# A change to a kernel

A Trainium2 kernel in raw Bass. Each change is traced through the code before it is run; then its result is given, and at the end why.

## The inputs

From the reference program:

~~~python
kernel_name = 'mk_perceiver_d2_seqx_r8_e2c65c'
~~~

The reference program's inputs, by name, type and shape:

~~~text
x: float32 [4, 128, 128]
ctx_1024: float32 [4, 2048, 128]
L0_xattn_Wq: float32 [128, 128]
L0_xattn_bq: float32 [128]
L0_xattn_Wk: float32 [128, 128]
L0_xattn_bk: float32 [128]
L0_xattn_Wv: float32 [128, 128]
L0_xattn_bv: float32 [128]
L0_xattn_Wo: float32 [128, 128]
L0_xattn_bo: float32 [128]
L0_attn_W_in: float32 [128, 512]
L0_attn_conv_w: float32 [256, 1, 4]
L0_attn_conv_b: float32 [256]
L0_attn_W_x: float32 [256, 40]
L0_attn_W_dt: float32 [8, 256]
L0_attn_b_dt: float32 [256]
L0_attn_A_log: float32 [256, 16]
L0_attn_D: float32 [256]
L0_attn_W_out: float32 [256, 128]
L0_ffn_w_gate: float32 [512, 128]
L0_ffn_w_up: float32 [512, 128]
L0_ffn_w_down: float32 [128, 512]
L1_xattn_Wg: float32 [128, 128]
L1_xattn_bg: float32 [128]
L1_xattn_Wo: float32 [128, 128]
L1_xattn_bo: float32 [128]
L1_attn_w_qkv: float32 [384, 128]
L1_attn_w_proj: float32 [128, 128]
L1_attn_b_proj: float32 [128]
L1_attn_rel_bias_table: float32 [32, 16]
L1_ffn_W1: float32 [512, 128]
L1_ffn_b1: float32 [512]
L1_ffn_W2: float32 [128, 512]
L1_ffn_b2: float32 [128]
~~~

## The kernel

This version passes the check below. Parts that the changes do not touch are left out, as marked.

~~~python
from contextlib import ExitStack
import concourse.bass as bass
from concourse import mybir
ALU = mybir.AluOpType
ACT = mybir.ActivationFunctionType
F32 = mybir.dt.float32
BF16 = mybir.dt.bfloat16
AX = mybir.AxisListType.X
P = 128
NB = 4
D = 128
T = NB * P
NH, HD = 16, 8
HG = 4
NG = NH // HG
KEYS = 2048
NC = KEYS // P
DH = 2
NS = 16
DTR = 8
CONV = 4
INNER = 512
IC = INNER // P
NDA = 4
# ... lines 25 to 33 left out
EARLY = [("x", T), ("ident", P), ("wqT", D), ("wkT", D), ("wvT", D)]
COLS = [("bq", 1), ("bk", 1), ("bv", 1), ("head_mask", HG), ("conv_b", DH), ("b_dt", DH), ("d_skip", DH),
        ("a_log", DH * NS), ("b1", IC), ("bg", 1), ("one_hot", BC), ("woT", D), ("head_rows", D)]
LATE = [("w_in", 4 * P), ("w_x", DH * DBC), ("w_dt", DH * P), ("w_out", DH * D), ("w_gateT", INNER),
        ("w_upT", INNER), ("w_downT", INNER), ("w1T", INNER), ("w2T", INNER), ("wgT", D), ("wo1", D),
        ("wqkvT", 3 * D), ("w_projT", D), ("bias_table", NH), ("bias_hot", 2 * P)]
ROWS = ["bo0", "bo1", "b_proj", "b2"]
LAG = 2
INVERSE, INVERSE_T, VALUES, SCALE, PROJECT, ADD, RSTD, NORM, TURN = 6, 7, 8, 9, 10, 11, 11, 12, 13
def due(t, stage):
    b = (t - stage) // NG
    return b if (t - stage) % NG == 0 and 0 <= b < NB else None
STEPS = NG * (NB - 1) + TURN + 1, 4 * NB
# ... lines 47 to 56 stand in the diff
        out[name] = (at, at + width)
        at += width
    return out, at
def two_layers(nc, early, cols, late, rows, ctx_T, taps, ctx, out):
    st = ExitStack()
    with st:
        def sb(name, shape, dt=F32):
            return st.enter_context(nc.sbuf_tensor(name, shape, dt))
        def sem(name):
# ... lines 66 to 75 left out
        def C(name, i=0, n=1):
            return cols_sb[:, co[name][0] + i:co[name][0] + i + n]
        def L(name):
            return late_sb[:, la[name][0]:la[name][1]]
        def row(name):
            return rows_sb[:, ROWS.index(name), :]
        ident = E("ident")
# ... lines 83 to 113 left out
        def turn(branch, shape, dt=F32, at=None):
# ... lines 115 to 118 left out
            at = used.get(branch, 0) if at is None else at
            used[branch] = at + words
            assert used[branch] <= REGION, (branch, used[branch])
            flat = region[:, at:at + words]
# ... lines 123 to 129 left out
        wz = turn("heads", [2, HG, NG, HG, HD], at=used["ssm"])
# ... lines 131 to 137 left out
        w_tap = turn("ssm", [CONV, DH * P])
        xn_pad = turn("ssm", [NB, CONV - 1 + P])
        used["ssm"] = loop_at + 4 * T
        sp = turn("ssm", [DH, 3, T])
        bc_rest = turn("ssm", [T])
        dt_low = turn("ssm", [T])
        state = turn("ssm", [3, T], at=loop_at)
        c_sb = turn("ssm", [2, T])
        read = turn("ssm", [3, T])
        skip = turn("skip", [DH, P], at=loop_at + 12 * T)
        y2 = turn("ssm", [DH, T])
# ... lines 149 to 158 stand in the diff
        wq = [sb(f"wq_{n}", [P, INNER], BF16) for n in w_names]
        w_pair = sb("w_pair", [2, 1])
        w_diag = sb("w_diag", [2, 2])
        q_abs = sb("q_abs", [P, NB])
        q_step = sb("q_step", [P, NB])
        q_inv = sb("q_inv", [P, NB])
        q_mul = sb("q_mul", [P, NB])
        q_gate = sb("q_gate", [P, NB])
        q_up = sb("q_up", [P, NB])
# ... lines 168 to 206 left out
        bank = [st.enter_context(nc.psum_tensor(f"bank{i}", [P, 512], F32)) for i in range(8)]
# ... lines 208 to 215 left out
        def sums_bank(v):
            return bank[2 if v == 2 * NB - 1 else 7]
        def turned_xn(n, b):
            at = bank[[7 - b % 2 * 4, 6 if b else 7, 5 + b % 2, 7 if b == 3 else b][n]]
            return at[:, 3 * P:4 * P] if n == 1 else at[:, b * P:b * P + P]
        def turned_xq(b):
            return bank[0 if b % 2 else 7][:, 0:P // 2].bitcast(BF16)
        def kv_bank(v, i):
# ... lines 224 to 230 stand in the diff
            bc_hi bc_parts dt_sb dt_ps sp_abs sp_exp dt_base delta delta_rest du du_rest read_last skip a_neg pads k_pads b_ps c_ps c_sb
            decay drive drive_pe b_tok_ps b_tok duT duT_sb du_B state read y y2 out_ps q_mul q_rnd h_mul h_rnd xq q_gate xqT xqT_sb gate_ps up_ps silu
            hid hq hqT hqT_sb down g_ps g_sb g_scores c_gate_ps c_gate row_max shift p2 p2T p2T_sb mix mix_sb
            fin ext ext_ps ext_row rng z_inv z_out xnT_all xq8 hid_ps hid_sb h_round h_clip h_q h_q_last down8""".split()
        S = {n: sem("s_" + n) for n in names}
        ctx_T_in = [sem(f"s_ctx_T_in{b}") for b in range(NB)]
        ctx_T_rest_in = sem("s_ctx_T_rest_in")
        ctx_in = [sem(f"s_ctx_in{b}") for b in range(NB)]
        def done(ins, name):
            return ins.then_inc(S[name], 1)
        block = st.enter_context(nc.Block())
        @block.sync
        def _(sp_):
            sp_.dma_start(early_sb[:, :], early).then_inc(S["early_in"], 16)
            for half, here in ((slice(0, NC // 2), ctx_T_in[0]), (slice(NC // 2, NC), ctx_T_rest_in)):
                sp_.dma_start(ctx_T_sb[:, 0, half, :], ctx_T[0][:, half, :]).then_inc(here, 16)
            sp_.dma_start(cols_sb[:, :], cols).then_inc(S["cols_in"], 16)
            for b in range(1, NB):
                sp_.dma_start(ctx_T_sb[:, b, :, :], ctx_T[b]).then_inc(ctx_T_in[b], 16)
            sp_.dma_start(rows_sb[:, :, :].rearrange("p r d -> p (r d)"),
# ... lines 251 to 256 stand in the diff
            sp_.wait_ge(S["state"], 2)
            skewed = bass.AP(bias_dram, 0, [[P * (REL + 2), NH], [REL + 2, P], [1, REL]])
            sp_.dma_start(skewed, bias_vec[:, None, 0:REL].to_broadcast([NH, P, REL])).then_inc(S["bias_out"], 16)
            sp_.wait_ge(S["bias_out"], 16)
            sp_.wait_ge(S["x_ready"], 3 * NB)
            by_query = bass.AP(bias_dram, P - 1, [[REL + 1, P], [P * (REL + 2), NH], [1, P]])
            sp_.dma_start(rel_bias[:, :, :], by_query).then_inc(S["bias_in"], 16)
            for b in (0, 2):
                sp_.wait_ge(S["x_ready"], 5 * NB + b + 1)
                sp_.dma_start(out[b], X[6][:, b, :]).then_inc(S["stored"], 16)
            sp_.wait_ge(S["stored"], 16 * NB)
        @block.gpsimd
        def _(pool):
# ... lines 270 to 274 left out
            done(pool.memset(ones[:, :], 1.0), "ones_set")
            link(pool.memset(wz[:, :, :, :, :, :].rearrange("p i j g k d -> p (i j g k d)"), 0.0))
            done(pool.memset(v_heads[:, :, :, :, :, :].rearrange("p b j g k d -> p (b j g k d)"), 0.0), "pads")
            done(pool.memset(xn_pad[:, :, 0:CONV - 1], 0.0), "pads")
            done(pool.memset(decay[:, :, 0:T:P], 0.0), "pads")
            pool.wait_ge(S["early_in"], 16)
            for i, name in enumerate(("wkT", "wvT")):
# ... lines 282 to 284 left out
            def add_bias(i, name):
                pool.wait_ge(S["rows_in"], 16)
                if i:
                    pool.wait_ge(S["x_ready"], NB * i)
                else:
                    pool.wait_ge(S["early_in"], 16)
                done(pool.tensor_tensor(xb[:, :, :], X[i], row(name)[:, None, :].to_broadcast([P, NB, D]), ALU.add),
                     "xb_ready")
            add_bias(0, "bo0")
            pool.wait_ge(S["late_in"], 16)
            pool.wait_ge(S["taps_in"], 16)
            for j in range(CONV):
                done(pool.tensor_tensor(w_tap[:, j, :], L("w_in")[:, 0:DH * P], w_tap[:, j, :], ALU.mult), "w_tap")
            pool.wait_ge(S["w_scaled"], 1)
            def quantise_weight(i):
# ... lines 300 to 302 left out
                link(pool.tensor_scalar(w_tmp[:, :], L(w_names[i]), w_inv[:, i:i + 1], ROUND, ALU.mult, ALU.add))
                link(pool.tensor_scalar(w_tmp[:, :], w_tmp[:, :], ROUND + top_q, ROUND - top_q, ALU.min, ALU.max))
                done(pool.tensor_scalar(wq[i][:, :], w_tmp[:, :], -ROUND, 1.0, ALU.add, ALU.mult), "w_quant")
# ... lines 306 to 309 left out
            done(pool.tensor_tensor(delta[:, 1, :], du[:, 1, :], sp[:, 1, 1, :], ALU.add), "delta_rest")
            pool.wait_ge(S["delta_rest"], 1)
            pool.wait_ge(S["u"], DH * len(SSM_GROUPS))
            done(pool.tensor_tensor(du[:, 1, :], delta[:, 1, :], u[:, 1, :], ALU.mult), "du_rest")
            for k in range(NS * DH - 1):
# ... lines 315 to 319 left out
                done(pool.tensor_tensor(read[:, k % 3, :], state[:, k % 3, :], c_sb[:, n % 2, :], ALU.mult), "read")
# ... lines 321 to 326 left out
        def _(act):
            steps = [0]
            def link(ins):
                done(ins, "act_step")
                steps[0] += 1
                act.wait_ge(S["act_step"], steps[0])
            def rsqrt_var(i, b):
                act.wait_ge(S["ln_mv"], NB * i + b + 1)
                link(act.activation(lnv[:, b:b + 1], mv[:, b, 1:2], ACT.Ln, bias=eps_col[:, :]))
                done(act.activation(rstd[:, b:b + 1], lnv[:, b:b + 1], ACT.Exp, scale=-0.5), "ln_rstd")
            def copy_xn_T(n, b):
                act.wait_ge(S["xnT"], NB * n + b + 1)
                dst = xn_pad[:, b, CONV - 1:] if n == 1 else xn_T[:, b * P:b * P + P]
                if n == 1:
                    act.wait_ge(S["pads"], 2)
                done(act.activation(dst, turned_xn(n, b), ACT.Copy), "xnT_sb")
            def keys(v):
                act.wait_ge(S["kv_ps"], 2 * v + 2 if v else 1)
                act.wait_ge(S["k_pads"], 1)
                for g in range(NG):
                    rows = slice(32 * g, 32 * g + 32)
                    ins = act.activation(k_groups[rows, g, v * P:v * P + P], bank[6][rows, 0:P], ACT.Identity,
                                         bias=C("bk")[rows, :])
                    if v == 0 and g < NG - 1:
                        done(ins, "k_first")
                done(ins, "k_sb")
            def values(v):
                act.wait_ge(S["kv_ps"], 2 * v + 2)
                done(act.activation(v_T[:, :], kv_bank(v, 1)[:, P:2 * P], ACT.Identity, bias=C("bv")), "vT_sb")
# ... lines 356 to 371 stand in the diff
            def heads_out(v):
                act.wait_ge(S["pv"], v + 1)
                if v >= 1:
                    act.wait_ge(S["attn"], v)
                done(act.activation(o_T[:, :], bank[5][:, 0:P], ACT.Copy), "o_sb")
            def self_keys(b):
                act.wait_ge(S["kv_ps"], 2 * NB + 1 + b // (NB - 1))
                for g in range(NG):
                    rows = slice(32 * g, 32 * g + 32)
                    ins = act.activation(k_groups[rows, g, b * P:b * P + P], bank[6][rows, b * P:b * P + P], ACT.Copy)
                done(ins, "k_sb")
            def attention(ph):
                for t in range(STEPS[ph]):
                    if ph == 0 and t % NG == 3 and t // NG + 1 < NB:
                        keys(t // NG + 1)
                    if t < 4 * NB:
# ... lines 388 to 394 left out
                        src = bank[t % 3][:, :].rearrange("p (h k) -> p h k", h=HG) if ph == 0 else neg_biased[:, t % 3]
                        for j in range(HG):
                            h = HG * g + j
                            ins = act.activation(probs[:, w % 4, j, :], src[:, j, :], ACT.Exp,
                                                 bias=neg_max[:, w % 4, j:j + 1], scale=1.0 if ph == 0 else -1.0,
# ... lines 400 to 418 left out
            act.wait_ge(S["early_in"], 16)
            act.wait_ge(S["eps_set"], 1)
# ... lines 421 to 426 left out
            act.wait_ge(S["cols_in"], 16)
            keys(0)
            copy_xn_T(0, 2)
            copy_xn_T(0, 3)
            done(act.activation(one_hot_b[:, :], C("one_hot", 0, BC), ACT.Copy), "consts")
            done(act.activation(ident_b[:, :], ident, ACT.Copy), "consts")
            done(act.activation(ident_255[:, :], ident[0:2 * IC, 0:2 * IC], ACT.Copy, scale=INV255), "consts")
            a_rates = a_neg[:, :, :].rearrange("p a n -> p (a n)")
            link(act.activation(a_rates, C("a_log", 0, DH * NS), ACT.Exp))
            done(act.activation(a_rates, a_rates, ACT.Copy, scale=-1.0), "a_neg")
            attention(0)
# ... lines 438 to 445 stand in the diff
            act.wait_ge(S["dbc_ps"], 1)
            done(act.activation(dt_low[96:96 + DTR, :], bank[6][96:96 + DTR, :], ACT.Copy), "dt_sb")
            done(act.activation(bc_parts[:, :], bank[6][0:3 * BC, :], ACT.Copy), "bc_hi")
            act.preload_act_table_set("natural_log_exp_and_others")
            for hf in range(DH):
                act.wait_ge(S["dt_ps"], hf + 1)
                done(act.activation(sp[:, hf, 0, :], bank[4 + hf][:, :], ACT.Abs, bias=C("b_dt", hf)), "sp_abs")
            for hf in range(DH):
                act.wait_ge(S["sp_abs"], hf + 1)
                link(act.activation(sp[:, hf, 2, :], sp[:, hf, 0, :], ACT.Exp, scale=-1.0))
                done(act.activation(sp[:, hf, 1, :], sp[:, hf, 2, :], ACT.Ln, bias=1.0), "sp_exp")
# ... lines 457 to 477 left out
            for k in range(NS * DH):
# ... lines 479 to 485 left out
                dst = decay[:, k % NDA, :].rearrange("p (b t) -> p b t", b=NB)[:, :, 1:]
                src = delta[:, hf, :].rearrange("p (b t) -> p b t", b=NB)[:, :, 1:]
                done(act.activation(dst, src, ACT.Exp, scale=a_neg[:, hf, n:n + 1]), "decay")
# ... lines 489 to 500 left out
            for b in range(NB):
                act.wait_ge(S["q_mul"], b // 2 + 1)
                done(act.activation(q_rnd[:, b, :], xn[:, b, :], ACT.Identity, scale=q_mul[:, b:b + 1],
                                    bias=round_col[:, :]), "q_rnd")
# ... lines 505 to 507 left out
            def silu(b):
                act.wait_ge(S["q_gate"], 1)
                act.wait_ge(S["gate_ps"], b + 1)
                done(act.activation(sw[:, b, :], bank[1 + b % 2][:, :], ACT.Silu, scale=q_gate[:, b:b + 1]), "silu")
            def round_hidden(b):
                act.wait_ge(S["h_mul"], b // 2 + 1)
                done(act.activation(h_rnd[:, b, :], hid[:, b, :], ACT.Identity, scale=h_mul[:, b:b + 1],
                                    bias=round_col[:, :]), "h_rnd")
# ... lines 516 to 557 left out
            for b in range(NB):
                act.wait_ge(S["shift"], b + 1)
                for g in range(4):
# ... lines 561 to 564 left out
                    done(act.activation(p2[:, b % 2, g, :], bank[g][:, :], ACT.Exp, bias=shift[:, b:b + 1],
# ... lines 566 to 583 left out
            for c in range(IC):
                act.wait_ge(S["hid_ps"], c + 1)
                done(act.activation(h_T[:, c, :], bank[c][:, :], ACT.Gelu, scale=zs[:, 0, 5:6],
                                    bias=C("b1", c)), "hid_sb")
            act.wait_ge(S["z_inv"], 2)
            for c in range(IC - 1):
                done(act.activation(h_r1[:, c, :], h_T[:, c, :], ACT.Identity, scale=zs[:, 1, 1:2], bias=round_col[:, :]),
                     "h_round")
            act.wait_ge(S["h_clip"], 1)
            done(act.activation(h_q[:, IC - 1, :], h_r2[:, IC - 1, :], ACT.Identity, bias=neg_round[:, :]), "h_q_last")
            for b in (1, 3):
                act.wait_ge(S["x_ready"], 5 * NB + b + 1)
                act.dma_start(out[b], X[6][:, b, :]).then_inc(S["stored"], 16)
        @block.vector
        def _(dve):
            steps = [0]
            def link(ins):
                done(ins, "dve_step")
                steps[0] += 1
                dve.wait_ge(S["dve_step"], steps[0])
            def mark(ins):
                done(ins, "dve_step")
                steps[0] += 1
                return steps[0]
            def after(step):
                dve.wait_ge(S["dve_step"], step)
# ... lines 610 to 614 left out
            def normed(i, b):
                dve.wait_ge(S["ln_rstd"], NB * i + b + 1)
                done(dve.tensor_scalar(xn[:, b, :], X[i][:, b, :], mv[:, b, 0:1], rstd[:, b:b + 1],
                                       ALU.subtract, ALU.mult), "xn")
            def place_values(b, src):
                src = src.rearrange("p (g j d) -> p g j d", g=NG, j=HG)
                for j in range(HG):
                    ins = dve.tensor_copy(v_heads[:, b, j, :, j, :], src[:, :, j, :])
                return ins
            def keys_values(v):
                dve.wait_ge(S["v_tok_ps"], v + 1)
                done(place_values(v, v_tok_at(v)), "v_sb")
            def reduce_weight(i):
                dve.wait_ge(S["late_in"], 16)
                done(dve.tensor_reduce(w_red[:, i:i + 1], L(w_names[i]), AX, ALU.add if i < 3 else ALU.max,
                                       apply_absolute_value=True), "w_red")
# ... lines 631 to 636 stand in the diff
            def weight_inverses():
                dve.wait_ge(S["w_all"], 1)
                link(dve.tensor_scalar(w_scale[:, 3:5], bank[6][:, 8:10], INV127, 1e-8, ALU.mult, ALU.max))
                done(dve.reciprocal(w_inv[:, :], w_scale[:, :]), "w_scaled")
            def queries(ph, b):
                dve.wait_ge(S["q_ps"], (2 if b else 1) if ph == 0 else 3 + b // (NB - 1))
                dve.wait_ge(S["cols_in"], 16)
                cols = slice(b * P, b * P + P)
                for j in range(HG):
                    if ph == 0:
                        ins = dve.tensor_scalar(q_heads[:, j, cols], bank[5][:, cols], C("bq"), C("head_mask", j),
                                                ALU.add, ALU.mult)
                    else:
                        ins = dve.tensor_scalar(q_heads[:, j, cols], bank[5][:, cols], C("head_mask", j), None,
                                                ALU.mult)
# ... lines 652 to 658 left out
            def scaled(v):
# ... lines 660 to 663 left out
                done(dve.tensor_tensor(attn_T[:, v % 2, :], o_T[:, :], sums_bank(v)[:, P:2 * P], ALU.mult), "attn")
            def inverse(v):
                dve.wait_ge(S["probs"], 4 * v + 4)
                if v >= 2:
                    dve.wait_ge(S["invT_ps"], v - 1)
                done(dve.reciprocal(inv_sum[:, v % 2, :], row_sum[:, v % 2, :]), "inv_sum")
            def inverse_turned(v):
                dve.wait_ge(S["invT_ps"], v + 1)
                if v >= 1:
                    dve.wait_ge(S["spread_ps"], v)
                done(dve.tensor_copy(inv_T[:, :], sums_bank(v)[0:NH, 0:P]), "invT_sb")
            def token_extremes(b):
# ... lines 676 to 681 stand in the diff
                    if t < 4 * NB:
                        w = ph * 16 + t
                        b, g = t // NG, t % NG
                        if ph == 0 and t == 3:
                            dve.wait_ge(S["pads"], 1)
                            keys_values(0)
                        dve.wait_ge(S["scores"], w + 1)
                        src = bank[t % 3][:, :].rearrange("p (h k) -> p h k", h=HG)
                        if ph == 0:
                            if w >= 4:
                                dve.wait_ge(S["probs"], w - 3)
                            done(dve.tensor_reduce(neg_max[:, w % 4, :], src, AX, ALU.max, negate=True), "neg_max")
                        else:
                            dve.wait_ge(S["bias_in"], 16)
                            dve.wait_ge(S["probs"], w - 2)
                            for j in range(HG):
                                ins = dve.tensor_tensor_reduce(neg_biased[:, t % 3, j, :], src[:, j, :],
                                                               rel_bias[:, HG * g + j, :], -1.0, HIGHEST,
                                                               ALU.add, ALU.min, neg_max[:, w % 4, j:j + 1])
# ... lines 701 to 713 left out
                    if due(t, ADD) is not None:
# ... lines 715 to 718 left out
                        done(dve.tensor_tensor(X[i_out][:, b, :], bank[5][:, 2 * P:3 * P], xb[:, b, :], ALU.add),
# ... lines 720 to 726 left out
                        inverse(ph * NB + due(t, INVERSE))
                    if due(t, INVERSE_T) is not None:
                        inverse_turned(ph * NB + due(t, INVERSE_T))
                    if ph == 0 and t % NG == 0 and 0 < t // NG < NB:
                        keys_values(t // NG)
                    if ph == 0 and WEIGHTS <= t < WEIGHTS + 5:
                        reduce_weight(t - WEIGHTS)
                    if ph == 0 and t == WEIGHTS + 5:
# ... lines 735 to 740 stand in the diff
                dve.wait_ge(S["ext_ps"], 2 * i + 2)
                link(dve.tensor_reduce(rng[:, i, :], bank[7][:, 256:256 + 2 * IC].rearrange("p (m c) -> p m c", m=2),
                                       AX, ALU.max))
            def affine_step(i):
                z = zs[:, i, :]
                link(dve.tensor_scalar(z[:, 0:1], rng[:, i, 0:1], rng[:, i, 1:2], 1e-8, ALU.add, ALU.max))
                done(dve.reciprocal(z[:, 1:2], z[:, 0:1]), "z_inv")
                dve.wait_ge(S["z_inv"], i + 1)
            def affine_bounds(i, w):
                z = zs[:, i, :]
                at = mark(dve.tensor_scalar(z[:, 7:8], rng[:, i, 1:2], z[:, 1:2], 255.0, ALU.mult, ALU.mult))
                done(dve.tensor_tensor(z[:, 5:6], z[:, 0:1], w_scale[:, w:w + 1], ALU.mult), "z_out")
                after(at)
                link(dve.tensor_scalar(z[:, 2:3], z[:, 7:8], ROUND, ROUND, ALU.add, ALU.max))
                link(dve.tensor_scalar(z[:, 6:7], z[:, 2:3], ROUND + 255.0, -1.0, ALU.min, ALU.mult))
                mark(dve.tensor_scalar(z[:, 3:4], z[:, 6:7], 2.0 * ROUND, None, ALU.add))
                link(dve.tensor_scalar(z[:, 4:5], z[:, 6:7], 2.0 * ROUND, 255.0, ALU.add, ALU.add))
            done(dve.memset(eps_col[:, :], EPS), "eps_set")
# ... lines 759 to 761 left out
            dve.wait_ge(S["early_in"], 16)
# ... lines 763 to 777 left out
            for hf in range(DH):
                dve.wait_ge(S["sp_abs"], hf + 1)
                ins = dve.tensor_scalar(du[:, hf, :], bank[4 + hf][:, :], C("b_dt", hf), 0.0, ALU.add, ALU.max)
# ... lines 781 to 783 left out
            done(dve.tensor_tensor(delta[:, 0, :], du[:, 0, :], sp[:, 0, 1, :], ALU.add), "delta")
            dve.wait_ge(S["delta"], 1)
            dve.wait_ge(S["u"], DH * (len(SSM_GROUPS) - 1) + 1)
            done(dve.tensor_tensor(du[:, 0, :], delta[:, 0, :], u[:, 0, :], ALU.mult), "du")
            def drive(k):
# ... lines 789 to 794 left out
                done(dve.tensor_tensor(bank[3 + k % 3][:, :], du[:, hf, :], bank[spread_bank(n)][:, :], ALU.mult), "drive")
            dve.wait_ge(S["du"], 1)
            drive(0)
            for k in range(NS * DH):
# ... lines 799 to 811 left out
                done(dve.tensor_tensor_scan(state[:, k % 3, :], decay[:, k % NDA, :], bank[3 + k % 3][:, :], 0.0,
                                            ALU.mult, ALU.add), "state")
# ... lines 814 to 817 left out
            done(dve.tensor_tensor(read[:, last % 3, :], state[:, last % 3, :], c_sb[:, (NS - 1) % 2, :], ALU.mult),
                 "read_last")
            dve.wait_ge(S["gate_sb"], len(SSM_GROUPS))
            for hf in range(DH):
                dve.wait_ge(S["y"], DH * (NS - 1) + hf + 1)
                done(dve.tensor_tensor(y2[:, hf, :], bank[6 + hf][:, :], gate[:, hf, :], ALU.mult), "y2")
            for b in range(NB):
                dve.wait_ge(S["out_ps"], b + 1)
                done(dve.tensor_tensor(X[2][:, b, :], bank[b][:, 0:P], X[1][:, b, :], ALU.add), "x_ready")
                moments(2, b)
            def token_steps(src, size, step, inv, mul, pair, ready, between=()):
                cols = slice(2 * pair, 2 * pair + 2)
                between = list(between) + [None] * 3
                at = mark(dve.tensor_reduce(size[:, cols], src[:, cols, :], AX, ALU.max, apply_absolute_value=True))
                if between[0]:
                    between[0]()
                after(at)
                at = mark(dve.tensor_scalar(step[:, cols], size[:, cols], 1e-5, None, ALU.max))
                if between[1]:
                    between[1]()
                after(at)
                at = mark(dve.reciprocal(inv[:, cols], step[:, cols]))
                if between[2]:
                    between[2]()
                after(at)
                done(dve.tensor_scalar(mul[:, cols], inv[:, cols], 127.0, None, ALU.mult), ready)
# ... lines 844 to 851 left out
            done(dve.tensor_scalar(q_gate[:, :], q_step[:, :], w_scale[:, 0:1], INV127, ALU.mult, ALU.mult), "q_gate")
            link(dve.tensor_scalar(q_up[:, :], q_step[:, :], w_scale[:, 1:2], INV127, ALU.mult, ALU.mult))
            for b in range(NB):
                dve.wait_ge(S["q_rnd"], b + 1)
                done(dve.tensor_scalar(xq[:, b, :], q_rnd[:, b, :], -ROUND, None, ALU.add), "xq")
            def hidden(b):
                dve.wait_ge(S["silu"], b + 1)
                dve.wait_ge(S["up_ps"], b + 1)
                done(dve.scalar_tensor_tensor(hid[:, b, :], bank[3 + b % 2][:, :], q_up[:, b:b + 1], sw[:, b, :],
                                              ALU.mult, ALU.mult), "hid")
            def rounded(b):
                dve.wait_ge(S["h_rnd"], b + 1)
                done(dve.tensor_scalar(hq[:, b, :], h_rnd[:, b, :], -ROUND, None, ALU.add), "hq")
# ... lines 865 to 871 left out
            link(dve.tensor_scalar(h_out[:, :], h_step[:, :], w_scale[:, 2:3], INV127, ALU.mult, ALU.mult))
            rounded(2)
            rounded(3)
            for b in range(NB):
                dve.wait_ge(S["down"], b + 1)
                done(dve.scalar_tensor_tensor(X[3][:, b, :], bank[7 if b % 2 else 0][:, 0:D], h_out[:, b:b + 1],
                                              X[2][:, b, :], ALU.mult, ALU.add), "x_ready")
# ... lines 879 to 885 left out
            def shifts(b):
                dve.wait_ge(S["row_max"], 4 * b + 4)
                link(dve.tensor_reduce(top[:, b:b + 1], row_max[:, b, :], AX, ALU.max))
                link(dve.tensor_tensor(top_c[:, b:b + 1], top[:, b:b + 1], c_gate[:, b:b + 1], ALU.add))
                done(dve.tensor_tensor(shift[:, b:b + 1], c_gate[:, b:b + 1], top_c[:, b:b + 1], ALU.subtract), "shift")
            def finish_gated(b):
                dve.wait_ge(S["p2"], 4 * b + 4)
                link(dve.tensor_reduce(sums[:, b:b + 1], part_sum[:, b, :], AX, ALU.add))
# ... lines 894 to 896 left out
                done(dve.scalar_tensor_tensor(X[4][:, b, :], bank[7][:, 128 + (b % 2) * P:256 + (b % 2) * P],
                                              inv[:, b:b + 1], xb[:, b, :], ALU.mult, ALU.add), "x_ready")
# ... lines 899 to 929 left out
            def late_normed(b):
                dve.wait_ge(S["ln_rstd"], 5 * NB + b + 1)
                done(dve.tensor_scalar(xn[:, b, :], late_proj(b), mv[:, b, 0:1], rstd[:, b:b + 1],
                                       ALU.subtract, ALU.mult), "xn")
# ... lines 934 to 950 left out
            rounded_at = mark(dve.tensor_scalar(t1, bank[6][:, :], zs[:, 0, 1:2], ROUND, ALU.mult, ALU.add))
            affine_bounds(0, 3)
            after(rounded_at)
            link(dve.tensor_scalar(t2, t1, zs[:, 0, 3:4], zs[:, 0, 4:5], ALU.max, ALU.min))
            done(dve.tensor_scalar(xq_T[:, :], t2, -ROUND, None, ALU.add), "xq8")
# ... lines 956 to 963 left out
            rounded_at = mark(dve.tensor_scalar(h_r1[:, last, :], h_T[:, last, :], zs[:, 1, 1:2], ROUND,
                                                ALU.mult, ALU.add))
            affine_bounds(1, 4)
            def clip(c):
                if c == last:
                    after(rounded_at)
# ... lines 970 to 972 left out
                return done(ins, "h_clip") if c == last else mark(ins)
            def quantised(c):
                done(dve.tensor_scalar(h_q[:, c, :], h_r2[:, c, :], -ROUND, None, ALU.add), "h_q")
            first_at = clip(0)
            clip(last)
            after(first_at)
            quantised(0)
            for c in (1, 2):
                after(clip(c))
# ... lines 982 to 984 left out
            for b in range(NB):
                dve.wait_ge(S["down8"], b + 1)
                done(dve.scalar_tensor_tensor(X[6][:, b, :], bank[3 + b][:, 0:D], zs[:, 1, 5:6], xb[:, b, :],
                                              ALU.mult, ALU.add), "x_ready")
        @block.tensor
        def _(pe):
            def mm(dst, lhsT, rhs, start=True, stop=True):
                return pe.matmul(dst, lhsT, rhs, start=start, stop=stop)
            def turn_xn(i, n, b):
# ... lines 994 to 1006 left out
                done(pe.transpose(turned_xn(n, b), xn[:, b, :], ident), "xnT")
            def keep_warm(n, at):
                for _ in range(n):
                    mm(bank[at][:, 0:2 * P], ones[:, :].bitcast(BF16)[:, 0:P], ones[:, :].bitcast(BF16))
            def keys_values(v, i):
# ... lines 1012 to 1015 left out
                for j in range(HG):
                    pe.wait_ge(ctx_T_rest_in if v == 0 and j >= HG // 2 else ctx_T_in[v], 16)
                    for g in range(NG):
                        ins = mm(kv_bank(v, i)[32 * g:32 * g + 32, i * P:i * P + P],
                                 wz[:, i, j, g].rearrange("p k d -> p (k d)"),
                                 ctx_T_sb[:, v, NG * j + g, :], j == 0, j == HG - 1)
                done(ins, "kv_ps")
            def turn_values(v):
                pe.wait_ge(S["k_sb"], v + 1)
                pe.wait_ge(S["vT_sb"], v + 1)
                done(pe.transpose(v_tok_at(v), v_T[:, :], ident), "v_tok_ps")
            def weight_sums():
                pe.wait_ge(S["v_sb"], NB)
                pe.wait_ge(S["late_in"], 16)
                pe.wait_ge(S["ones_set"], 1)
# ... lines 1031 to 1036 stand in the diff
                done(mm(bank[6][:, 8:10], ones[0:2, :], w_diag[:, :]), "w_all")
            def channels(i, part):
# ... lines 1039 to 1044 stand in the diff
                                 L("w_in")[:, (DH + hf) * P:(DH + hf + 1) * P], xn_pad[:, b0:b1, CONV - 1:])
                    done(ins, "gates_ps")
                    return
                pe.wait_ge(S["w_tap"], CONV)
                conv_bank, col = conv_at[part]
                for j in range(CONV):
                    ins = mm(bank[conv_bank][:, col:col + n], w_tap[:, j, part * P:part * P + P],
                             xn_pad[:, b0:b1, j:j + P], j == 0, j == CONV - 1)
                done(ins, "conv_ps")
            def self_queries_keys(b0, b1):
                cols = slice(b0 * P, b1 * P)
                pe.wait_ge(S["xnT_sb"], 3 * NB + b1)
                if b0:
                    pe.wait_ge(S["q_heads"], NB + b0)
                    pe.wait_ge(S["k_sb"], NB + b0)
                done(mm(bank[5][:, cols], L("wqkvT")[:, 0:D], xn_T[:, cols]), "q_ps")
                done(mm(bank[6][:, cols], L("wqkvT")[:, D:2 * D], xn_T[:, cols]), "kv_ps")
            def self_values():
                pe.wait_ge(S["xnT_sb"], 4 * NB)
                for b in range(NB):
                    ins = mm(bank[7][:, b * P:b * P + P], xn_T[:, b * P:b * P + P], L("wqkvT")[:, 2 * D:3 * D])
                done(ins, "v_ps")
            def turn_probs(w):
# ... lines 1068 to 1072 left out
                for j in range(HG):
                    ins = pe.transpose(bank[3 + w % 2][:, j * P:j * P + P], probs[:, w % 4, j, :], ident)
                done(ins, "probs_T_ps")
            def turn_inverse(ph, b):
# ... lines 1077 to 1086 left out
                done(pe.transpose(sums_bank(v)[0:NH, 0:P], inv_sum[:, v % 2, :], ident), "invT_ps")
            def heads(ph, b):
# ... lines 1089 to 1096 left out
                for j in range(HG):
                    for g in range(NG):
                        ins = mm(bank[5][32 * g:32 * g + 32, 0:P],
# ... lines 1100 to 1102 left out
            def spread_inverse(ph, b):
                v = ph * NB + b
                pe.wait_ge(S["invT_sb"], v + 1)
                done(mm(sums_bank(v)[:, P:2 * P], C("head_rows", 0, D)[0:NH, :], inv_T[:, :]), "spread_ps")
            def attention(ph):
                w_o = C("woT", 0, D) if ph == 0 else L("w_projT")
                for t in range(STEPS[ph]):
                    if t < 4 * NB:
# ... lines 1111 to 1118 left out
                        for j in range(HG):
                            ins = mm(bank[t % 3][:, j * P:j * P + P],
# ... lines 1121 to 1127 left out
                    if ph == 0 and t == 1:
                        pe.wait_ge(S["xnT_sb"], NB)
                        done(mm(bank[5][:, P:T], E("wqT"), xn_T[:, P:T]), "q_ps")
# ... lines 1131 to 1145 left out
                    if ph == 0:
                        for group, part in CHANNELS.get(t, ()):
                            channels(group, part)
# ... lines 1149 to 1154 left out
                    if due(t, PROJECT) is not None:
                        v = ph * NB + due(t, PROJECT)
                        pe.wait_ge(S["attn"], v + 1)
                        done(mm(bank[5][:, 2 * P:3 * P], attn_T[:, v % 2, :], w_o), "proj")
                    if ph == 0 and t == WEIGHTS + 5:
                        weight_sums()
                    if ph == 0 and t == WEIGHTS + 6:
                        spread_maxima()
            pe.wait_ge(S["ones_set"], 1)
            keep_warm(FILLS["early_in"], 7)
            pe.wait_ge(S["early_in"], 16)
            pe.wait_ge(S["wz"], HG)
            turn_xn(0, 0, 0)
            turn_xn(0, 0, 1)
            pe.wait_ge(S["xnT_sb"], 1)
# ... lines 1170 to 1177 stand in the diff
                    pe.wait_ge(S["u"], DH * i + hf + 1)
                    ins = mm(bank[6][0:DBC, cols], L("w_x")[:, hf * DBC:(hf + 1) * DBC], u[:, hf, cols],
                             hf == 0, hf == DH - 1)
            done(ins, "dbc_ps")
            pe.wait_ge(S["dt_sb"], 1)
            for hf in range(DH):
                done(mm(bank[4 + hf][:, :], L("w_dt")[96:96 + DTR, hf * P:hf * P + P], dt_low[96:96 + DTR, :]), "dt_ps")
            keep_warm(FILLS["bc_parts"], 7)
            pe.wait_ge(S["bc_parts"], 2)
            pe.wait_ge(S["consts"], 2)
            def spread_b(n):
# ... lines 1189 to 1192 left out
                else:
                    pe.wait_ge(S["gate_sb"], len(SSM_GROUPS))
                if n not in BY_PE:
                    done(mm(bank[spread_bank(n)][:, :], one_hot_b[0:3 * BC, n:n + 1].to_broadcast([3 * BC, P]),
                            bc_parts[:, :]), "b_ps")
            def spread_c(n):
                if n >= 1:
                    pe.wait_ge(S["c_sb"], n)
                done(mm(bank[2][:, :], one_hot_b[0:3 * BC, NS + n:NS + n + 1].to_broadcast([3 * BC, P]),
                        bc_parts[:, :]), "c_ps")
            def tokens_of_b():
                pe.wait_ge(S["dt_base"], 1)
                for b in range(NB):
                    for hf in range(DH):
                        ins = mm(bank[5][:, b * NS:b * NS + NS], u[:, hf, b * P:b * P + P],
                                 L("w_x")[:, hf * DBC:hf * DBC + NS], hf == 0, hf == DH - 1)
                done(ins, "b_tok_ps")
            def turn_du(hf):
# ... lines 1211 to 1214 left out
                for b in range(NB):
                    ins = pe.transpose(bank[1][:, b * P:b * P + P], du[:, hf, b * P:b * P + P], ident)
                done(ins, "duT")
            def drive(k):
# ... lines 1219 to 1221 left out
                for b in range(NB):
                    ins = pe.transpose(bank[3 + k % 3][:, b * P:b * P + P], du_B[:, b, hf, :], ident)
# ... lines 1224 to 1230 left out
            for hf in range(DH):
                mm(bank[6 + hf][:, :], skip[:, hf, :], u[:, hf, :], True, False)
            for k in range(NS * DH):
# ... lines 1234 to 1248 left out
                done(mm(bank[6 + hf][:, :], ident, read[:, k % 3, :], False, n == NS - 1), "y")
            for hf in range(DH):
                pe.wait_ge(S["y2"], hf + 1)
                for b in range(NB):
                    ins = mm(bank[b][:, 0:P], y2[:, hf, b * P:b * P + P],
                             L("w_out")[:, hf * D:hf * D + D], hf == 0, hf == DH - 1)
# ... lines 1255 to 1261 left out
            def gate_up(b):
# ... lines 1263 to 1266 left out
                done(mm(bank[1 + b % 2][:, :], xq_T[:, b * P:b * P + P], wq[0][:, :]), "gate_ps")
                if b >= 2:
                    pe.wait_ge(S["hid"], b - 1)
                done(mm(bank[3 + b % 2][:, :], xq_T[:, b * P:b * P + P], wq[1][:, :]), "up_ps")
# ... lines 1271 to 1278 left out
            def down(b):
# ... lines 1280 to 1283 left out
                for c in range(IC):
                    ins = mm(bank[7 if b % 2 else 0][:, 0:D], hq_T[:, b, c, :], wq[2][:, c * P:c * P + P],
# ... lines 1286 to 1306 left out
            def gated_queries(b):
# ... lines 1308 to 1310 left out
                done(mm(bank[4 + b % 2][:, b * P:b * P + P], L("wgT"), xn_T[:, b * P:b * P + P]), "g_ps")
            def gated_scores(b, g):
                if b >= 1:
                    pe.wait_ge(S["p2"], 4 * (b - 1) + g + 1)
                done(mm(bank[g][:, :], g_T[:, b * P:b * P + P],
                        ctx_T_sb[:, b, 4 * g:4 * g + 4, :].rearrange("p c k -> p (c k)")), "g_scores")
            def mix(b, g):
# ... lines 1318 to 1322 left out
                for c in range(4):
                    ins = mm(bank[6][:, (b % 2) * P:(b % 2) * P + P], ctx_sb[:, b, HG * c + g, :], p2_T[:, w % 4, c, :],
                             g == 0 and c == 0, g == 3 and c == 3)
                done(ins, "mix")
            def project_mix(b):
# ... lines 1328 to 1332 left out
                done(mm(bank[7][:, 128 + (b % 2) * P:256 + (b % 2) * P], mix_T[:, b % 2, :], L("wo1")), "fin")
# ... lines 1334 to 1343 left out
            for b in range(NB):
                ins = mm(bank[7][:, b:b + 1], xn_T[:, b * P:b * P + P], C("bg"))
# ... lines 1346 to 1349 left out
            for b in range(NB):
                for g in range(4):
# ... lines 1352 to 1355 left out
                    for c in range(4):
                        ins = pe.transpose(bank[4 + w % 2][:, c * P:c * P + P], p2[:, b % 2, g, c * P:c * P + P], ident)
# ... lines 1358 to 1371 left out
            def late_project(b):
# ... lines 1373 to 1375 left out
                mm(late_proj(b), ident, xb[:, b, :], True, False)
                pe.wait_ge(S["attn"], v + 1)
                done(mm(late_proj(b), attn_T[:, v % 2, :], L("w_projT"), False, True), "proj")
            def turn_last_xn(b):
                pe.wait_ge(S["xn"], 5 * NB + b + 1)
                ins = pe.transpose(bank[6][:, b * P:b * P + P], xn[:, b, :], ident)
                if b == NB - 1:
                    done(ins, "xnT_all")
            def extremes(i):
                pe.wait_ge(S["ext"], NB + i)
                done(pe.transpose(bank[7][0:2 * IC, 384:512], ext[:, i, :, :].rearrange("p m c -> p (m c)"), ident),
                     "ext_ps")
                pe.wait_ge(S["ext_row"], i + 1)
                done(mm(bank[7][:, 256:256 + 2 * IC], ext_row[:, i:i + 1].to_broadcast([2 * IC, P]), ident_255[:, :]),
# ... lines 1390 to 1401 left out
            pe.wait_ge(S["consts"], 3)
# ... lines 1403 to 1406 left out
            for c in range(IC):
                done(mm(bank[c][:, :], wq[3][:, c * P:c * P + P], xq_T[:, :]), "hid_ps")
            extremes(1)
            for i, c in enumerate((0, 1, IC - 1, 2)):
# ... lines 1411 to 1414 left out
                for b in range(NB):
                    ins = mm(bank[3 + b][:, 0:D], h_q[:, c, b * P:b * P + P], wq[4][:, c * P:c * P + P],
# ... lines 1417 to 1431 left out
def packed(inputs):
    import numpy as np
    a = {k: np.asarray(v) for k, v in inputs.items()}
    def rows_of(m, at=0):
        out = np.zeros((P, m.shape[1]), np.float32)
        out[at:at + m.shape[0]] = m
# ... lines 1438 to 1440 left out
    def col(v):
# ... lines 1442 to 1453 left out
    early = {"x": a["x"].transpose(1, 0, 2).reshape(P, T), "ident": np.eye(P, dtype=np.float32),
             "wqT": a["L0_xattn_Wq"].T, "wkT": a["L0_xattn_Wk"].T, "wvT": a["L0_xattn_Wv"].T}
    cols = {"bq": col(a["L0_xattn_bq"]), "bk": col(a["L0_xattn_bk"]), "bv": col(a["L0_xattn_bv"]), "head_mask": head_mask,
            "conv_b": col(a["L0_attn_conv_b"]),
            "b_dt": col(a["L0_attn_b_dt"]), "d_skip": col(a["L0_attn_D"]), "a_log": by_chunk(a["L0_attn_A_log"]),
            "b1": col(a["L1_ffn_b1"]), "bg": col(a["L1_xattn_bg"]), "one_hot": one_hot,
            "woT": a["L0_xattn_Wo"].T, "head_rows": head_rows}
    late = {"w_in": a["L0_attn_W_in"], "w_x": by_chunk(w_x), "w_dt": rows_of(a["L0_attn_W_dt"], 96),
# ... lines 1462 to 1467 left out
    return {
        "early": np.ascontiguousarray(np.concatenate([early[n] for n, _ in EARLY], 1)),
        "cols": np.ascontiguousarray(np.concatenate([cols[n] for n, _ in COLS], 1)),
        "late": np.ascontiguousarray(np.concatenate([late[n] for n, _ in LATE], 1)),
        "rows": np.ascontiguousarray(np.concatenate(rows)),
        "ctx_T": np.ascontiguousarray(context.reshape(NB, P, NG, HG, D).transpose(0, 4, 3, 2, 1).reshape(NB, D, NC, P)),
        "taps": np.ascontiguousarray(a["L0_attn_conv_w"].reshape(DH * P, CONV).T.reshape(-1)),
        "ctx": np.ascontiguousarray(context),
    }
def kernel(**inputs):
    import concourse.bacc as bacc
    from concourse.bass_utils import run_bass_kernel_spmd
    arrays = packed(inputs)
# ... lines 1481 to 1486 left out
~~~

## The check

Each version is built for the chip and then run in the instruction-level simulator with its race detector on. The run must end, and the outputs must be finite and agree with the reference within bounds. A version can fail by a data race, a semaphore race, a deadlock, NaN or inf, wrong values, a read of memory that it has not written, or a refusal by the build. The simulator fills memory that was never written with NaN and refuses most reads of bytes that still belong to an earlier tile. The race detector takes semaphore waits and drains, with what follows from them, as order. Queue order serves between TensorE's matmuls and transposes, except in the row-tile case below; on another engine it does not order a compute instruction's write after an earlier compute instruction's read, whatever the distance. It also counts as data races, when nothing orders them, two engines on one PSUM bank and 32-partition quadrant, reads included; two matmuls from different row tiles of one tiling mode into one bank and quadrant; and two Pool instructions in which different Q7 cores both read or both write the same 16 partitions, the cores being counted from each operand's start partition. A wait on an engine's compute instruction covers its earlier compute instructions. Most reads of SBUF or PSUM bytes last written under another tensor's name are refused, padding included.

## Change 1, to the kernel above

~~~diff
--- before.py
+++ after.py
@@ -47,10 +47,12 @@
 BY_PE = tuple(range(5, NS, 2))
 WEIGHTS = 9
 LAST_TURN, LAST_QK = 2, 6
-CHANNELS = {17: [(0, 0)], 18: [(0, 1)], 23: [(0, "gates"), (1, "gates")], 25: [(1, 0), (1, 1)]}
+CHANNELS = {18: [(0, "inputs")], 20: [(0, "gates")], 22: [(1, "inputs")]}
+CONVOLVE = {18: (0, 3), 19: (0, 1), 22: (1, 3), 23: (1, 1)}
 FILLS = {"early_in": 20, "bc_parts": 16, "hidden": 12, "hidden_rest": 12, "swiglu_out": 4}
-SSM_GROUPS = [(0, 2, [(0, 0), (0, 2 * P)], (1, 0)), (2, 3, [(2, 0), (2, P)], (2, 2 * P)),
+SSM_GROUPS = [(0, 2, [(0, 0), (0, 2 * P)], (1, 0)), (2, 3, [(2, 0), (2, P)], (4, 2 * P)),
               (3, 4, [(3, 0), (5, 0)], (4, 0))]
+LAST_GROUP = len(SSM_GROUPS) - 1
 def places(fields):
     at, out = 0, {}
     for name, width in fields:
@@ -149,10 +151,12 @@
         du_T = turn("ssm", [NB, DH, P])
         du_B = turn("ssm", [NB, DH, P])
         b_tok = sb("b_tok", [P, NB, NS])
+        tap_cols = sb("tap_cols", [P, CONV * DH])
         w_red = sb("w_red", [P, 5])
         w_scale = sb("w_scale", [P, 5])
         w_inv = sb("w_inv", [P, 5])
         w_tmp = sb("w_tmp", [P, INNER])
+        tap_rows = w_tmp[0:CONV * DH, 0:P]
         q_heads = turn("heads", [HG, T], at=8960)
         probs_T = turn("heads", [2 * NG, HG, P])
         w_names = ["w_gateT", "w_upT", "w_downT", "w1T", "w2T"]
@@ -224,7 +228,7 @@
             return bank[4 if v == 0 and i == 1 else 6]
         def v_tok_at(v):
             return bank[6 if v else 4][:, 2 * P:3 * P]
-        names = """taps_in early_in cols_in late_in rows_in bias_out bias_in stored consts ones_set eps_set act_step dve_step
+        names = """taps_in tap_rows_in tap_cols xi_ps conv_sb early_in cols_in late_in rows_in bias_out bias_in stored consts ones_set eps_set act_step dve_step
             pool_step w_red w_diag w_all w_scaled w_quant bias_vec bias_sb ln_mv ln_rstd xn xnT xnT_sb x_ready
             xb_ready q_ps q_heads wz kv_ps k_first k_sb vT_sb v_tok_ps v_ps v_sb scores neg_max probs probs_T_ps
             probs_T_sb pv inv_sum invT_ps invT_sb spread_ps o_sb attn proj gates_ps conv_ps w_tap u gate_sb dbc_ps
@@ -251,6 +255,7 @@
                           rows.partition_broadcast(P)).then_inc(S["rows_in"], 16)
             sp_.dma_start(late_sb[:, :], late).then_inc(S["late_in"], 16)
             sp_.dma_start(w_tap[:, :, :].rearrange("p j c -> p (j c)"), taps.partition_broadcast(P)).then_inc(S["taps_in"], 16)
+            sp_.dma_start(tap_rows, taps.rearrange("(r p) -> r p", p=P)).then_inc(S["tap_rows_in"], 16)
             for b in range(NB):
                 sp_.dma_start(ctx_sb[:, b, :, :], ctx[b].rearrange("(p r) d -> p r d", r=NC)).then_inc(ctx_in[b], 16)
             sp_.wait_ge(S["bias_sb"], 1)
@@ -356,16 +361,22 @@
             def channel_inputs(i):
                 b0, b1, conv_at, _ = SSM_GROUPS[i]
                 n = (b1 - b0) * P
+                if i < LAST_GROUP:
+                    act.wait_ge(S["conv_sb"], i + 1)
+                    for hf in range(DH):
+                        cols = slice(b0 * P, b1 * P)
+                        done(act.activation(u[:, hf, cols], u[:, hf, cols], ACT.Silu, bias=C("conv_b", hf)), "u")
+                    return
                 for hf in range(DH):
                     shared = conv_at[0][0] == conv_at[1][0]
-                    act.wait_ge(S["conv_ps"], DH * i + (DH if shared else hf + 1))
+                    act.wait_ge(S["conv_ps"], DH if shared else hf + 1)
                     at, col = conv_at[hf]
                     done(act.activation(u[:, hf, b0 * P:b1 * P], bank[at][:, col:col + n], ACT.Silu,
                                         bias=C("conv_b", hf)), "u")
             def gates(i):
                 b0, b1, _, (gate_bank, at) = SSM_GROUPS[i]
                 n = (b1 - b0) * P
-                act.wait_ge(S["gates_ps"], i + 1)
+                act.wait_ge(S["gates_ps"], len(SSM_GROUPS) if i else 1)
                 done(act.activation(gate[:, :, b0 * P:b1 * P],
                                     bank[gate_bank][:, at:at + DH * n].rearrange("p (h t) -> p h t", h=DH),
                                     ACT.Silu), "gate_sb")
@@ -438,8 +449,8 @@
             channel_inputs(0)
             channel_inputs(1)
             gates(0)
+            channel_inputs(2)
             gates(1)
-            channel_inputs(2)
             gates(2)
             for hf in range(DH):
                 done(act.activation(skip[:, hf, :], ident, ACT.Copy, scale=C("d_skip", hf)), "skip")
@@ -631,6 +642,7 @@
             def weight_sums():
                 dve.wait_ge(S["bias_vec"], 1)
                 done(dve.tensor_copy(bias_vec[:, :], bank[6][0:NH, 2 * P:4 * P]), "bias_sb")
+                done(dve.tensor_copy(tap_cols[:, :], bank[6][:, 16:16 + CONV * DH]), "tap_cols")
                 link(dve.tensor_reduce(w_pair[:, :], bank[6][0:2, P:2 * P], AX, ALU.max))
                 link(dve.tensor_scalar(w_scale[:, 0:3], bank[6][:, 0:3], 1.0 / (INNER * D), 1e-5, ALU.mult, ALU.max))
                 done(dve.tensor_scalar(w_diag[:, :], ident[0:2, 0:2], w_pair[:, 0:1], None, ALU.mult), "w_diag")
@@ -676,6 +688,29 @@
                 dve.wait_ge(S["xn"], 5 * NB + b + 1)
                 dve.tensor_reduce(ext[:, 0, 0, b:b + 1], xn[:, b, :], AX, ALU.max)
                 done(dve.tensor_reduce(ext[:, 0, 1, b:b + 1], xn[:, b, :], AX, ALU.min, negate=True), "ext")
+            conv_at_step = {}
+            def convolve(i, first):
+                b0, b1, conv_at, _ = SSM_GROUPS[i]
+                n = (b1 - b0) * P
+                if first == CONV - 1:
+                    dve.wait_ge(S["tap_cols"], 1)
+                    dve.wait_ge(S["xi_ps"], i + 1)
+                for j in (first, first - 1):
+                    lag = CONV - 1 - j
+                    for hf in range(DH):
+                        at, col = conv_at[hf]
+                        src = bank[at][:, col:col + n].rearrange("p (b t) -> p b t", b=b1 - b0)
+                        dst = u[:, hf, b0 * P:b1 * P].rearrange("p (b t) -> p b t", b=b1 - b0)
+                        if lag:
+                            after(conv_at_step[hf])
+                            ins = dve.scalar_tensor_tensor(dst[:, :, lag:], src[:, :, 0:P - lag], tap_cols[:, j * DH + hf:j * DH + hf + 1],
+                                                           dst[:, :, lag:], ALU.mult, ALU.add)
+                        else:
+                            ins = dve.tensor_scalar(dst, src, tap_cols[:, j * DH + hf:j * DH + hf + 1], None, ALU.mult)
+                        if j == 0 and hf == DH - 1:
+                            done(ins, "conv_sb")
+                        else:
+                            conv_at_step[hf] = mark(ins)
             def attention(ph):
                 i_out = 1 if ph == 0 else 5
                 for t in range(STEPS[ph]):
@@ -735,6 +770,8 @@
                         weight_sums()
                     if ph == 0 and t == WEIGHTS + 6:
                         weight_inverses()
+                    if ph == 0 and t in CONVOLVE:
+                        convolve(*CONVOLVE[t])
             def range_of_all(i):
                 dve.wait_ge(S["ext_ps"], 2 * i + 1)
                 done(dve.tensor_reduce(ext_row[:, i:i + 1], bank[7][0:2 * IC, 384:512], AX, ALU.max), "ext_row")
@@ -1031,6 +1068,8 @@
                 pe.wait_ge(S["w_red"], 5)
                 mm(bank[6][:, 0:3], ones[:, :], w_red[:, 0:3])
                 pe.transpose(bank[6][0:2, P:2 * P], w_red[:, 3:5], ident)
+                pe.wait_ge(S["tap_rows_in"], 16)
+                mm(bank[6][:, 16:16 + CONV * DH], tap_rows, ident[0:CONV * DH, 0:CONV * DH])
                 done(mm(bank[6][0:NH, 2 * P:4 * P], L("bias_table")[0:NBUCKET, :], L("bias_hot")[0:NBUCKET, :]), "bias_vec")
             def spread_maxima():
                 pe.wait_ge(S["w_diag"], 1)
@@ -1039,6 +1078,11 @@
                 b0, b1, conv_at, (gate_bank, at) = SSM_GROUPS[i]
                 n = (b1 - b0) * P
                 pe.wait_ge(S["xnT_sb"], NB + b1)
+                if part == "inputs":
+                    for hf, (at, col) in enumerate(conv_at):
+                        ins = mm(bank[at][:, col:col + n], L("w_in")[:, hf * P:hf * P + P], xn_pad[:, b0:b1, CONV - 1:])
+                    done(ins, "xi_ps")
+                    return
                 if part == "gates":
                     for hf in range(DH):
                         ins = mm(bank[gate_bank][:, at + hf * n:at + hf * n + n],
@@ -1170,8 +1214,8 @@
             done(mm(bank[5][:, 0:P], E("wqT"), xn_T[:, 0:P]), "q_ps")
             keys_values(0, 0)
             attention(0)
-            for part in (0, 1, "gates"):
-                channels(2, part)
+            for group, part in ((2, 0), (2, 1), (1, "gates"), (2, "gates")):
+                channels(group, part)
             for i, (b0, b1, _, _) in enumerate(SSM_GROUPS):
                 cols = slice(b0 * P, b1 * P)
                 for hf in range(DH):
~~~

### Trace

1. Hunks in order.
 - Constants: `CHANNELS` becomes {18: (0,"inputs"), 20: (0,"gates"), 22: (1,"inputs")}. `CONVOLVE` is new. Group 1's gates move from bank 2 to bank 4, column 256. `LAST_GROUP` = 2.
 - Buffers: `tap_cols` [128, 8] fp32, and `tap_rows`, a view of `w_tmp[0:8, 0:128]`.
 - Semaphores: `tap_rows_in`, `tap_cols`, `xi_ps`, `conv_sb`.
 - Sync: one DMA into `tap_rows`.
 - ScalarE: `channel_inputs` for groups 0 and 1 becomes Silu in place on `u`; the counts for `conv_ps` and `gates_ps` change; `channel_inputs(2)` now precedes `gates(1)`.
 - VectorE: a `tap_cols` copy in `weight_sums`, a new `convolve`, and calls to it.
 - TensorE: a tap matmul into bank 6, an "inputs" part, and a new tail order after `attention(0)`.

2. Tap layout. `taps` is `conv_w.reshape(DH*P, CONV).T.reshape(-1)`, so its flat index is j·256 + hf·128 + p. The view "(r p) -> r p" gives r = 2j + hf, with 8 rows. The matmul takes lhsT [8,128] and rhs ident[0:8,0:8], so the output is [128,8] with column r. `tap_cols[:, j * DH + hf]` selects the same column.

3. Who writes `tap_rows`? The DMA adds 16 to `tap_rows_in`, and TensorE waits for 16 before its matmul. The storage is `w_tmp`, which the Pool engine later overwrites. The Pool's `w_scaled` wait follows `w_all`, which follows `w_diag`. `w_diag` follows `bias_vec`, signalled by a TensorE instruction after the tap matmul. Read and overwrite are ordered, and the name is the same tensor.

4. Bank 6 at t = 14. The columns are 0:3, 128:256 (two partitions), 16:24 and 256:512 (NH partitions), with 8:10 later. None overlap. `first_mm` clears bits and not data, as the Trainium skill's PSUM page states, and each of these is a complete group. The tap operand starts at partition 0, as do the neighbours, so no different row tile appears. VectorE copies 16:24 after `bias_vec` ≥ 1. TensorE's next write there waits for `w_diag`, which is signalled after that copy. Closed.

5. Does "inputs" lose the ordering that the `w_tap` wait gave it? It reads `L("w_in")`. TensorE has already executed `pe.wait_ge(S["late_in"], 16)` in `weight_sums` at t = 14, before t = 18. It also reads `xn_pad[:, b0:b1, 3:]`, covered by `xnT_sb` ≥ NB + b1: 6 for group 0, 7 for group 1. Group 2 still waits for `w_tap` ≥ 4, and its pad columns are covered because `copy_xn_T` waits for `pads` ≥ 2.

6. Step timing. `STEPS[0]` = 12 + 13 + 1 = 26. TURN falls at t = 13, 17, 21, 25. Blocks 0 and 1 are turned by t = 17 and block 2 at t = 21, so the requests at 18 and 22 follow them. VectorE's NORM is at 12, 16, 20, ahead of `convolve` at 18 and 22, which sits at the end of the step. PROJECT on TensorE at 18 and 22 needs `attn` from SCALE at 17 and 21. No visible TensorE wait before `xi_ps` needs VectorE work behind the wait. No cycle.

7. Banks 0 and 2. Scores used t % 3: bank 0 last at t = 15, bank 2 at t = 14. Transposing the last probabilities, two steps behind, needs `probs`; its wait lines are left out, and the earlier version already wrote bank 0 at t = 17. Group 0 has n = 256, columns 0:256 and 256:512. Group 1 has n = 128, columns 0:128 and 128:256. Gates of group 0 at t = 20 go to bank 1, so TensorE does not touch bank 0 while VectorE reads it.

8. Convolution by hand. Group 0, t = 18: j = 3, lag 0, `tensor_scalar` for hf 0 and 1, each marked. Then j = 2, lag 1: `after(conv_at_step[hf])`, adding tap 2 times src[t−1] for t ≥ 1. At t = 19 come j = 1 (lag 2) and j = 0 (lag 3), each behind its predecessor's wait. The last, j = 0 with hf = 1, increments `conv_sb`. The old form multiplied tap j by `xn_pad[j:j+P]`, x[t−(3−j)] with zeros before the block. Slices start at lag within each block, so block boundaries stay clean. Each channel's tap factors out of the projection, so values agree up to fp32 rounding. Group 1 at 22 and 23 repeats this with one block; its first operations have lag 0, so stale `conv_at_step` entries are not used.

9. Operand legality. `scalar_tensor_tensor` has one PSUM tensor input, one SBUF tensor input equal to its output pattern, and a [128,1] SBUF scalar. The one-PSUM-input limit of the Trainium skill's PSUM page is met. `tap_cols` is read after a wait on its own semaphore.

10. ScalarE in place. `conv_sb` ≥ i+1 comes from VectorE's last write of group i and covers the hf = 0 one before it. `u` rises 2, 4, 6 as before; TensorE's waits DH·i + hf + 1 and VectorE's waits for 5 hold. Group 2's `conv_ps` is now 1 and 2; banks 3 and 5 differ, so the waits are hf + 1 = 1, 2. Correct.

11. Bank 4. Tail order is conv 0, conv 1, gates 1 (columns 256:512), gates 2 (0:256). Could ScalarE read gates 1 while TensorE writes gates 2? `gates(1)` waits for `len(SSM_GROUPS)` = 3, met only after both. The next TensorE write to bank 4, `dt_ps`, waits for `dt_sb`, issued on ScalarE after all gates. `gates(0)` waits for 1.

12. Later reuse. Bank 2 is rewritten by `spread_c(0)`. VectorE's reads lead to `conv_sb`, then `u`, then TensorE's wait for `u` in the w_x loop. Bank 0 follows the same chain.

13. Where does `u` lie? Its declaration is left out, and it is now written at t = 18 rather than after attention. `wz` is last read for block 3, before t = 18. `q_heads` starts at word 8960 with `probs_T` after it, and `w_tap` with `xn_pad` fit in four T words from `loop_at`. The printed lines do not show an overlap of `u` with a live head buffer, nor exclude one. Space grows by 32 bytes per partition, and four semaphores are few.

14. Weighing. Counts, banks, tap indices and queue order all hold in the printed lines. The riskiest new access is VectorE's early write of `u` in the shared region, with the in-place Silu behind it. `act.wait_ge(S["conv_sb"], i + 1)` closes the second part; the first rests on a placement not printed. The bank 4 sharing is closed by the wait for 3 in `gates`. The forecast is that the version passes, with a data race over `u` as the remaining alternative.

Verdict before the run: it passes the check (chance of passing: 80 in 100).

### Result

The version passed the check. It also gave the right result on a Trainium2 chip.

## Why change 1 passed

A near version failed with a data race:

~~~text
PsumBankConflict: PSUM bank conflict (core 0): Activation READ(bank4) and the earlier PE WRITE(bank4) both use PSUM bank 4, partitions 0-31, and nothing orders them: the earlier instruction is PE instruction #389 and engine Activation is only synchronized with PE instructions through #387.
Prior Instruction I-2713 :  PE Matmult out=[dt.float32@bank4_set+128:[[512, 128], [1, 128]]] in=[dt.float32@region_set+7564:[[15104, 128], [1, 128]], dt.float32@late_sb_set+384:[[4832, 128], [1, 128]]] start_tensor_calc=True stop_tensor_calc=True tile_size=(128, 128) tile_position=(0, 0)  update:S[s_gates_ps]++1
[cut]
~~~

From that version to this one:

~~~diff
--- before.py
+++ after.py
@@ -377,5 +377,5 @@
                 b0, b1, _, (gate_bank, at) = SSM_GROUPS[i]
                 n = (b1 - b0) * P
-                act.wait_ge(S["gates_ps"], i + 1)
+                act.wait_ge(S["gates_ps"], len(SSM_GROUPS) if i else 1)
                 done(act.activation(gate[:, :, b0 * P:b1 * P],
                                     bank[gate_bank][:, at:at + DH * n].rearrange("p (h t) -> p h t", h=DH),
~~~

The tightest place is PSUM bank 4. `SSM_GROUPS` now puts group 1's gates at `(4, 2 * P)`, beside group 2's at `(4, 0)`. The new tail of TensorE issues `(1, "gates"), (2, "gates")` back to back. ScalarE must not read group 1's columns while TensorE still writes group 2's. `act.wait_ge(S["gates_ps"], len(SSM_GROUPS) if i else 1)` makes it wait for 3, so both writes are complete.

The near version waited for `i + 1`, which is 2 for group 1. Its message fits exactly. PE #389 writes 128 columns from `bank4_set+128` with weights at `late_sb_set+384`, which is `(DH + hf) * P` for hf = 1: group 2's second gates matmul. Activation was synchronized only through #387, the matmul two before it, which is group 1's last. The message does not name the group; the offsets do.

The rule comes from the Trainium skill's PSUM page and the message: two engines in one bank and quadrant need an order, even at disjoint columns. The kernel before the change kept group 1's gates in bank 2, away from group 2's, and ScalarE had already waited in `channel_inputs(1)` for group 1's `conv_ps`, the other writes to bank 2, so `i + 1` was enough there. This version on a chip was run and was right; the near version on a chip is not run.

The trace in hindsight. The forecast was right. Step 11 decided it: it asked whether ScalarE could read gates 1 while TensorE writes gates 2, and closed that with the wait for 3, the very line that the near version lacks. Steps 7 and 13 rested partly on left-out lines: the wait before the last probability transposes, and the placement of `u`. The pass settles the race doubt over `u` for the checker, and the right chip result shows no damage there in that run.

To carry over: when two results read by another engine are moved into one PSUM bank, raise the reader's wait to cover the last write to that bank and quadrant, not just the write of the columns it reads, or make the later write wait for the read.
